# A change to a kernel

A Trainium2 kernel in raw Bass. Each change is traced through the code before it is run; then its result is given, and at the end why.

## The inputs

The reference program's inputs, by name, type and shape:

~~~text
x: float32 [8, 256, 512]
ctx_2048: float32 [8, 256, 512]
L0_xattn_Wq: float32 [256, 256]
L0_xattn_bq: float32 [256]
L0_xattn_Wk: float32 [256, 256]
L0_xattn_bk: float32 [256]
L0_xattn_Wv: float32 [256, 256]
L0_xattn_bv: float32 [256]
L0_xattn_Wo: float32 [256, 256]
L0_xattn_bo: float32 [256]
L0_ffn_rms_weight: float32 [512]
L0_ffn_router_w: float32 [512, 8]
L0_ffn_w_gate: float32 [8, 512, 256]
L0_ffn_w_up: float32 [8, 512, 256]
L0_ffn_w_down: float32 [8, 256, 512]
L0_ffn_sw_gate: float32 [512, 256]
L0_ffn_sw_up: float32 [512, 256]
L0_ffn_sw_down: float32 [256, 512]
~~~

## The kernel

This version passes the check below. Parts that the changes do not touch are left out, as marked.

~~~python
from contextlib import ExitStack
import concourse.bass as bass
from concourse import mybir
ALU = mybir.AluOpType
ACT = mybir.ActivationFunctionType
BF16 = mybir.dt.bfloat16
F32 = mybir.dt.float32
I32 = mybir.dt.int32
AX_X = mybir.AxisListType.X
P = 128
B, C, T = 8, 256, 512
HEADS, KCH = 16, 16
SCALE = float(KCH) ** -0.5
HALVES = 2 * B
HH = 8
CT = C // P
TT = T // P
GH = 4
UNITS = HH * TT
STEPS = UNITS // GH
LEAD = 16
MAXBUF = 4
PARTS = 3
Q_PART = (0, 0, 0, 1, 1, 2)
K_PART = (0, 1, 2, 0, 1, 0)
SROWS = KCH * len(Q_PART)
NBUF = 4
LN_EPS, RMS_EPS = 1e-5, 1e-6
E, F, D = 8, 256, T
FT, DT = F // P, D // P
NTILE = B * C // P
TOPK = 2
BLOCKS = NTILE * TOPK + E - 1
GT = 4
def xattn_ffn_kernel(nc, x, ctxt, wq, bq, wk, bk, wv, bv, wo, bo, rms_w, router_w, w_gate, w_up, w_down,
# ... lines 36 to 38 left out
    parts_dram = nc.dram_tensor("parts_dram", [NBUF, 2, PARTS, P, T], BF16, kind="Internal").ap()
    den_dram = nc.dram_tensor("den_dram", [HH, T], F32, kind="Internal").ap()
    rec_dram = nc.dram_tensor("rec_dram", [HH, T], F32, kind="Internal").ap()
    num_dram = nc.dram_tensor("num_dram", [HH // GH, GH, KCH, T], F32, kind="Internal").ap()
    blocks_in = nc.dram_tensor("blocks_in", [BLOCKS, P, D], F32, kind="Internal").ap()
    blocks_out = nc.dram_tensor("blocks_out", [BLOCKS, P, D], F32, kind="Internal").ap()
    rows_in = blocks_in.rearrange("k p d -> (k p) d")
    rows_out = blocks_out.rearrange("k p d -> (k p) d")
    out_t = out.rearrange("b (o p) t -> (b o) p t", p=P)
    rows_dram = nc.dram_tensor("rows_dram", [NBUF, PARTS, HH * TT, P], BF16, kind="Internal").ap()
    with ExitStack() as outer:
        def sem(name):
            return outer.enter_context(nc.semaphore(name))
        def sb(name, shape, dt=F32, stack=outer):
            return stack.enter_context(nc.sbuf_tensor(name, shape, dt))
        x_sb = sb("x_sb", [P, B * CT, T])
        ident = sb("ident", [P, P])
        zeros = sb("zeros", [P, D])
        stats = sb("stats", [P, B * CT, 6])
# ... lines 58 to 70 left out
        w_rt = sb("w_rt", [P, DT, E])
# ... lines 72 to 74 left out
        def asb(name, shape, dt=F32):
            return sb(name, shape, dt, attn_ctx)
        def aps(name, shape, dt=F32):
            return attn_ctx.enter_context(nc.psum_tensor(name, shape, dt))
# ... lines 79 to 150 left out
        x1_ready = sem("x1_ready")
        OUT_UNITS = (22, 23, 26, 28)
        LOOP_SLOTS = 4
        LOOPS = 3
        sp_wait_reg = [nc.sync.alloc_register(f"sp_wait{i}") for i in range(2)]
        def sync_wait(sp, *waits):
            for (_, value), reg in zip(waits, sp_wait_reg):
                if not isinstance(value, int):
                    sp.reg_mov(reg, value)
            for (sem, value), reg in zip(waits, sp_wait_reg):
                if isinstance(value, int):
                    sp.wait_ge(sem, value)
                else:
                    sp.wait_ge(zeros_ready, 1)
                    sp.wait_ge(sem, reg)
# ... lines 166 to 177 left out
        def at(per_slot, first, it):
            return first + per_slot * LOOP_SLOTS * it
        X1_START = CT + 1
        ATTN_START = 1
        LAST = CT * (B - 1)
# ... lines 183 to 202 left out
        def project_out(pe, s0, o, kt, bank, it):
            b0 = s0 // 2 - 1
            if kt == 0 and o == 0:
                pe.wait_ge(attn_ready, at(1, ATTN_START + 2 * (b0 + 1), it))
                pe.wait_ge(nm_copied, at(1, min(s0 + 2, HALVES), it))
            if kt == 0 and (not isinstance(it, int) or b0 > 0 or o > 0):
                pe.wait_ge(x1_ready, at(1, X1_START + 2 * b0 + o, it))
            mm = nc.tensor.matmul(bank, w_o[:, kt, o * P:(o + 1) * P], attn[:, b0 % 2, kt, :],
                                  start=(kt == 0), stop=(kt == CT - 1))
            if kt == CT - 1:
                mm.then_inc(y_ready, 1)
        def chained(dve, ins):
            count["step"] += 1
            ins.then_inc(dve_step, 1)
            dve.wait_ge(dve_step, count["step"])
        def row_stats(dve, lo, hi):
            for t in range(lo, hi):
                last = nc.vector.bn_stats(stats[:, t, :], x_sb[:, t, :])
            chained(dve, last)
            row_variance(dve, lo, hi)
        def row_variance(dve, lo, hi):
            for t in range(lo, hi):
                last = nc.vector.bn_aggr(mv[:, t, :], stats[:, t, :])
            chained(dve, last)
            nc.vector.tensor_scalar(rs_a[:, lo:hi], mv[:, lo:hi, 1], LN_EPS, None, ALU.add).then_inc(var_ready, 1)
# ... lines 228 to 234 left out
        def row_scale(dve, lo, hi, i):
            row_variance(dve, lo, hi)
            row_rstd(dve, lo, hi, i, rstd)
            chained(dve, nc.vector.tensor_tensor(rs_a[:, lo:hi], mv[:, lo:hi, 1], rstd[:, lo:hi], ALU.mult))
            chained(dve, nc.vector.tensor_tensor(rs_a[:, lo:hi], rs_a[:, lo:hi], rstd[:, lo:hi], ALU.mult))
            nc.vector.tensor_scalar(rs_a[:, lo:hi], rs_a[:, lo:hi], RMS_EPS, None, ALU.add).then_inc(var_ready, 1)
            row_rstd(dve, lo, hi, i + 1, rstd2)
            chained(dve, nc.vector.tensor_tensor(rstd[:, lo:hi], rstd[:, lo:hi], rstd2[:, lo:hi], ALU.mult))
        def invert(dve, n0, it):
            dve.wait_ge(den_loaded, at(16, 16 * (n0 + 1), it))
            nc.vector.reciprocal(den[:, :], den[:, :]).then_inc(den_inverted, 1)
        def divide(dve, n0, it):
            dve.wait_ge(rec_loaded, at(16, 16 * (n0 + 1), it))
            dve.wait_ge(num_loaded, at(16, 16 * (n0 + 1), it))
            half = attn[:, n0 // 2 % 2, n0 % 2, :]
            nc.vector.tensor_tensor(half, half, recip[:, :], ALU.mult).then_inc(attn_ready, 1)
        def residual(dve, s0, o, bank, it):
            b0 = s0 // 2 - 1
            dve.wait_ge(y_ready, 2 * b0 + o + 1 + 4 * it)
            t = CT * b0 + o + 2 * CT * it
            nc.vector.scalar_tensor_tensor(out=x_sb[:, t, :], in0=bank, scalar=bo_all[:, o:o + 1],
                                           in1=x_sb[:, t, :], op0=ALU.add, op1=ALU.add).then_inc(x1_ready, 1)
        def std(act, lo, hi, i):
            act.wait_ge(var_ready, i + 1)
            nc.scalar.activation(rs_b[:, lo:hi], rs_a[:, lo:hi], ACT.Sqrt).then_inc(std_ready, 1)
# ... lines 260 to 324 left out
            def _(pool):
                nc.gpsimd.memset(ident[:, :], 0.0).then_inc(ident_ready, 1)
                pool.wait_ge(ident_ready, 1)
                nc.gpsimd.affine_select(out=ident[:, :], in_=ident[:, :], compare_op=ALU.not_equal, fill=1.0,
                                        base=0, pattern=[[-1, P]], channel_multiplier=1).then_inc(ident_ready, 1)
                for b in range(2):
                    nc.gpsimd.dma_start(c_sb[:, b, :, :], c_t[b]).then_inc(c_loaded[b], 16)
                pool.wait_ge(ident_ready, 2)
                for i in range(NBUF):
                    nc.gpsimd.memset(k_stack[i][SROWS:SROWS + PARTS, :, :], 1.0).then_inc(ones_ready, 1)
                    pool.wait_ge(ones_ready, 2 * i + 1)
                    nc.gpsimd.memset(v_t[i][:, :, :, KCH:32], 1.0).then_inc(ones_ready, 1)
                    pool.wait_ge(ones_ready, 2 * i + 2)
                def split(n0, it):
                    for i in range(2):
                        pool.wait_ge(high_ready, at(2, 2 * n0 + i + 1, it))
                        nc.gpsimd.tensor_tensor(rest[:, i, :], qk32[:, i, :], parts[:, i, 0, :],
                                                ALU.subtract).then_inc(mid_rest_ready, 1)
                        pool.wait_ge(mid_ready, at(2, 2 * n0 + i + 1, it))
                        nc.gpsimd.tensor_tensor(parts[:, i, 2, :], rest[:, i, :], parts[:, i, 1, :],
                                                ALU.subtract).then_inc(low_ready, 1)
                split(0, 0)
                split(1, 0)
                split(2, 0)
                def load_c(n0, it):
                    b0 = n0 // 2
                    pool.wait_ge(v_ready, at(1, n0 - 2, it))
                    nc.gpsimd.dma_start(c_sb[:, b0 % 2, :, :], c_t[b0 + 2 * it]).then_inc(c_loaded[b0 % 2], 16)
                def clear_blocks(s0, it):
                    if s0 == 1:
                        pool.wait_ge(zeros_ready, 1)
                    for k in range(3):
                        nc.gpsimd.dma_start(blocks_in[3 * (s0 - 1) + k + 3 * LOOP_SLOTS * it], zeros[:, :]
                                     ).then_inc(zeroed, 16)
                def slot(s0, it, loop):
                    if s0 % 2 == 1 and (loop or s0 + 3 < HALVES):
                        load_c(s0 + 3, it)
                    if loop or s0 + 3 < HALVES:
                        split(s0 + 3, it)
                    if loop or 0 < s0 <= BLOCKS // 3:
                        clear_blocks(s0, it)
                slots(pool, slot, lambda *a: None)
                pool.wait_ge(zeroed, 16 * BLOCKS)
            @block.scalar
            def _(act):
                def qk_bias(n0, i, it):
                    act.wait_ge(qk_ready, at(2, 2 * n0 + i + 1, it))
                    if not (isinstance(it, int) and n0 == 0):
                        act.wait_ge(mid_rest_ready, at(2, 2 * n0 + i - 1, it))
                    nc.scalar.activation(qk32[:, i, :], proj_ps[:, :], ACT.Identity,
                                         bias=bqk[:, i, n0 % 2:n0 % 2 + 1]).then_inc(qk32_ready, 1)
                def v_copy(n0, it):
                    act.wait_ge(v_ready, at(1, n0 + 1, it))
                    if not (isinstance(it, int) and n0 < NBUF):
                        act.wait_ge(pv_done, at(STEPS, STEPS * (n0 - NBUF + 1), it))
                    nc.scalar.activation(v_t[n0 % NBUF][:, :, :, 0:KCH],
                                         proj_ps[:, :].rearrange("p (s h k) -> p s h k", s=TT, k=KCH),
                                         ACT.Copy).then_inc(vt_copied, 1)
                std(act, 0, CT, 0)
                act.wait_ge(b_loaded, 16 * 6)
                for n in range(3):
                    qk_bias(n, 0, 0)
                    qk_bias(n, 1, 0)
                    v_copy(n, 0)
                    if n == 1:
                        std(act, CT, 2 * CT, 1)
                def pv_copy(g0, it):
                    act.wait_ge(pv_done, at(STEPS, STEPS // 2 * (g0 + 1), it))
                    if g0 % 2 == 0 and g0 >= 2:
                        act.wait_ge(den_written, at(16, 16 * (g0 // 2), it))
                        act.wait_ge(num_written, at(16 * GH, 16 * GH * (g0 // 2), it))
                    nc.scalar.activation(pv_raw[:, g0 // 2 % 2, g0 % 2, :], pv_ps[:, :], ACT.Copy).then_inc(pv_copied, 1)
                def slot(s0, it, loop):
                    proj = loop or s0 + 3 < HALVES
                    for u in range(UNITS):
                        act.wait_ge(st_ready, at(UNITS, UNITS * s0 + u + 1, it))
                        k0 = STEPS * s0 + u // GH
                        if u % GH == 0 and (loop or k0 >= 2):
                            act.wait_ge(pv_done, at(STEPS, k0 - 1, it))
                        nc.scalar.activation(probs[:, k0 % 2, u % GH, :], st_ps[:, u % 2, :],
                                             ACT.Exp, scale=SCALE).then_inc(exp_done, 1)
                        if u == 2 and (loop or s0 > 0):
                            pv_copy(2 * s0 - 1, it)
                        if u == 18:
                            pv_copy(2 * s0, it)
                        if not loop and s0 == 0 and u == 24:
                            std(act, 2 * CT, B * CT, 2)
                        if s0 == HALVES - 1 and u in (4, 8):
                            std(act, 0, LAST, 3 + u // 8)
                        if proj and u in (3, 9):
                            qk_bias(s0 + 3, u // 9, it)
                        if proj and u == 16:
                            v_copy(s0 + 3, it)
                slots(act, slot, lambda s0, it, loop: pv_copy(2 * s0 - 1, it))
# ... lines 419 to 539 left out
                def tail(s0, it, loop):
                    pv(STEPS * s0 - 1, it)
# ... lines 542 to 557 left out
                def mid(n0, i, it):
                    dve.wait_ge(mid_rest_ready, at(2, 2 * n0 + i + 1, it))
                    nc.vector.tensor_copy(parts[:, i, 1, :], rest[:, i, :]).then_inc(mid_ready, 1)
# ... lines 561 to 617 left out
                def row_stats_of(s0, o, it):
                    t = CT * (s0 // 2 - 1) + o + 2 * CT * it
                    dve.wait_ge(x1_ready, X1_START + 2 * (s0 // 2 - 1) + o + 1 + 4 * it)
                    nc.vector.bn_stats(stats[:, bass.ds(t, 1), :], x_sb[:, bass.ds(t, 1), :]).then_inc(stats_ready, 1)
# ... lines 622 to 659 left out
        token_ctx = ExitStack()
        def tsb(name, shape, dt=F32):
            return sb(name, shape, dt, token_ctx)
        def tps(name, shape, dt=F32):
            return token_ctx.enter_context(nc.psum_tensor(name, shape, dt))
        w_gu = tsb("w_gu", [P, E, DT, 2 * F])
        GROUPS = NTILE // GT
        PER = E // GROUPS
        ht_dn = tsb("ht_dn", [P, GROUPS, DT * GT * P])
        w_dn = ht_dn.rearrange("p g (e a d) -> p (g e) a d", e=PER, a=FT)
        h_all = tsb("h_all", [P, NTILE, D])
        silu_g = attn[:, 0, :, :]
        h_in = attn[:, 1, :, :]
        sh_act = pv_raw
# ... lines 674 to 677 left out
        NR = 8
        rt = tsb("rt", [P, NR, NTILE, E])
        small = tsb("small", [P, 16, NTILE])
# ... lines 681 to 688 left out
        before = tsb("before", [P, P], BF16)
        ones_bf = tsb("ones_bf", [P, P], BF16)
        tr_ps = tps("tr_ps", [P, 2, D])
        lg_ps = tps("lg_ps", [P, NTILE, E])
# ... lines 693 to 708 left out
        cnt_ready = sem("cnt_ready")
        slots_ready = sem("slots_ready")
        blocks_ready = sem("blocks_ready")
        scattered = sem("scattered")
        shgu_ready = sem("shgu_ready")
        shsilu_done = sem("shsilu_done")
        shact_ready = sem("shact_ready")
        shdn_ready = sem("shdn_ready")
        shared_added = sem("shared_added")
# ... lines 718 to 722 left out
        act_ready = sem("act_ready")
        act_turned = sem("act_turned")
        actT_ready = sem("actT_ready")
        dn_ready = sem("dn_ready")
        y_copied = sem("y_copied")
        y_stored = [sem(f"y_stored{i}") for i in range(2)]
        GOT = NTILE // 2
        got = [[sem(f"got{c}_{i}") for i in range(GOT)] for c in range(TOPK)]
        mixed = sem("mixed")
        out_stored = sem("out_stored")
        def pairs(eng, step, n):
            rounds = (n - 4) // 2
            for t in range(3):
                step(t, 0)
            with eng.Fori(0, rounds) as it:
                step(3, it)
                step(4, it)
            for t in range(3 + 2 * rounds, n):
                step(t, 0)
        def inner(k0, lag, it):
            return k0 >= lag or not isinstance(it, int)
        with nc.Block() as block:
            @block.sync
            def _(sp):
                denominators(sp, HALVES - 1, 0)
                for e in range(E):
                    for w, at_col in ((w_gate, 0), (w_up, F)):
                        sp.dma_start(w_gu[:, e, :, at_col:at_col + F], w[e].rearrange("(a p) f -> p a f", p=P)
                                     ).then_inc(wgu_loaded, 16)
                def load_down(g):
                    sync_wait(sp, (shgu_ready, FT * (g + 1)))
                    for e in range(PER * g, PER * (g + 1)):
                        sp.dma_start(w_dn[:, e, :, :], w_down[e].rearrange("(a p) d -> p a d", p=P)).then_inc(wdn_loaded, 16)
                def load(k0, it):
                    src = blocks_in[k0 + 2 * it]
                    if inner(k0, 2, it):
                        sync_wait(sp, (in_turned, k0 - 1 + 2 * it))
                    sp.dma_start(h_in[:, k0 % 2, :], src).then_inc(in_loaded[k0 % 2], 16)
                for g in range(GROUPS - 1):
                    load_down(g)
                sync_wait(sp, (scattered, 16 * TOPK * NTILE))
                sync_wait(sp, (y_ready, CT * B))
                load(0, 0)
                load(1, 0)
                load_down(GROUPS - 1)
                with sp.Fori(0, (BLOCKS - 3) // 2) as it:
                    for k0 in range(2):
                        load(k0 + 2, it)
                load(BLOCKS - 1, 0)
                for t in range(NTILE):
                    sync_wait(sp, (mixed, t + 1))
                    sp.dma_start(out_t[t], x_sb[:, t, :]).then_inc(out_stored, 16)
                sync_wait(sp, (out_stored, 16 * NTILE))
            @block.gpsimd
            def _(pool):
                nc.gpsimd.iota(iota_i[:, :], [[1, 64]], base=0, channel_multiplier=0).then_inc(const_ready, 1)
                nc.gpsimd.memset(ones_bf[:, :], 1.0).then_inc(const_ready, 1)
                pool.wait_ge(const_ready, 2)
                nc.gpsimd.affine_select(out=before[:, :], in_=ones_bf[:, :], compare_op=ALU.is_ge, fill=0.0,
                                        base=-1, pattern=[[1, P]], channel_multiplier=-1).then_inc(const_ready, 1)
                pool.wait_ge(h_ready, NTILE)
                pool.wait_ge(slots_ready, 1)
                for t in range(NTILE):
                    for c in range(TOPK):
                        nc.gpsimd.indirect_dma_start(
                            rows_in, bass.IndirectOffsetOnAxis(ap=slot_i[:, c, t:t + 1], axis=0),
                            h_all[:, t, :], None).then_inc(scattered, 16)
                for i in range(2):
                    pool.wait_ge(y_stored[i], 16 * ((BLOCKS + 1 - i) // 2))
                pool.wait_ge(scattered, 16 * TOPK * NTILE)
                for t in range(NTILE):
                    if t >= GOT:
                        pool.wait_ge(mixed, t - GOT + 1)
                    for c in range(TOPK):
                        nc.gpsimd.indirect_dma_start(
                            h_all[:, TOPK * (t % GOT) + c, :], None, rows_out,
                            bass.IndirectOffsetOnAxis(ap=slot_i[:, c, t:t + 1], axis=0)).then_inc(got[c][t % GOT], 16)
            @block.scalar
            def _(act):
                def turn_h(t):
                    act.wait_ge(h_turned, t + 1)
                    dst = ht_dn[:, t // GT, :].rearrange("p (a s) -> p a s", a=DT)[:, :, t % GT * P:(t % GT + 1) * P]
                    nc.scalar.activation(dst, tr_ps[:, t % 2, :].rearrange("p (a t) -> p a t", a=DT),
                                         ACT.Copy).then_inc(ht_ready, 1)
                def silu(j):
                    act.wait_ge(shgu_ready, j + 1)
                    if j >= 2:
                        act.wait_ge(shact_ready, j - 1)
                    nc.scalar.activation(silu_g[:, j % 2, :], big_ps[:, 2 * (j % 2), :], ACT.Silu).then_inc(shsilu_done, 1)
                for t in range(10):
                    turn_h(t)
                silu(0)
                for t in range(10, LAST):
                    turn_h(t)
                silu(1)
                silu(2)
                std(act, LAST, NTILE, 5)
                std(act, LAST, NTILE, 6)
                for t in range(LAST, NTILE):
                    turn_h(t)
                silu(3)
                act.wait_ge(gap_ready, 1)
                nc.scalar.activation(small[:, 3, :], small[:, 2, :], ACT.Exp).then_inc(egap_ready, 1)
                for j in range(4, FT * GROUPS):
                    silu(j)
                def turn_in(k0, it):
                    act.wait_ge(in_turned, k0 + 1 + 2 * it)
                    if inner(k0, 2, it):
                        act.wait_ge(gu_ready, k0 - 1 + 2 * it)
                    nc.scalar.activation(h_t[:, k0 % 2, :, :], tr_ps[:, k0 % 2, :].rearrange("p (a t) -> p a t", a=DT),
                                         ACT.Copy).then_inc(inT_ready, 1)
                def y_copy(k0, it):
                    act.wait_ge(dn_ready, k0 + 1 + 2 * it)
                    if inner(k0, 2, it):
                        act.wait_ge(y_stored[k0 % 2], 16 * (k0 // 2) + 16 * it)
                    nc.scalar.activation(y_sb[:, k0 % 2, :], y_ps[:, k0 % 2, :], ACT.Copy).then_inc(y_copied, 1)
                    act.wait_ge(y_copied, k0 + 1 + 2 * it)
                    act.dma_start(blocks_out[k0 + 2 * it], y_sb[:, k0 % 2, :]).then_inc(y_stored[k0 % 2], 16)
                turn_in(0, 0)
                def step(k0, it):
                    act.wait_ge(gu_ready, k0 + 1 + 2 * it)
                    if k0 >= 1:
                        act.wait_ge(act_ready, k0 + 2 * it)
                    else:
                        act.wait_ge(shact_ready, FT * GROUPS)
                    nc.scalar.activation(silu_g[:, 0, 0:F], gu_ps[:, 0:F], ACT.Silu).then_inc(silu_done, 1)
                    if k0 + 1 < BLOCKS:
                        turn_in(k0 + 1, it)
                    if k0 >= 1:
                        y_copy(k0 - 1, it)
                pairs(act, step, BLOCKS)
                y_copy(BLOCKS - 1, 0)
            @block.tensor
            def _(pe):
                def logits(t):
                    pe.wait_ge(ht_ready, t + 1)
                    for a in range(DT):
                        at_a = a * GT * P + t % GT * P
                        mm = nc.tensor.matmul(lg_ps[:, t, :], ht_dn[:, t // GT, at_a:at_a + P], w_rt[:, a, :],
                                              start=(a == 0), stop=(a == DT - 1))
                    mm.then_inc(lg_ready, 1)
                def turn_h(t):
                    pe.wait_ge(h_ready, t + 1)
                    if t >= LAST:
                        pe.wait_ge(x1_ready, X1_START + CT * B - NTILE + t + 1)
                    elif t >= 2:
                        pe.wait_ge(ht_ready, t - 1)
                    for a in range(DT):
                        mm = nc.tensor.transpose(tr_ps[:, t % 2, a * P:(a + 1) * P], h_all[:, t, a * P:(a + 1) * P],
                                                 ident[:, :])
                    mm.then_inc(h_turned, 1)
                def shared_gates(j):
                    g, c = j // FT, j % FT
                    pe.wait_ge(ht_ready, GT * (g + 1))
                    if j >= 2:
                        pe.wait_ge(shact_ready, j - 1)
                    for i in range(2):
                        for a in range(DT):
                            mm = nc.tensor.matmul(big_ps[:, 2 * (j % 2) + i, :], sh_gu[:, a, i * F + c * P:i * F + (c + 1) * P],
                                                  ht_dn[:, g, a * GT * P:(a + 1) * GT * P],
                                                  start=(a == 0), stop=(a == DT - 1))
                    mm.then_inc(shgu_ready, 1)
                def shared_down(g):
                    for t in range(GT * g, GT * (g + 1)):
                        pe.wait_ge(shact_ready, FT * (g + 1))
                        if t < 2:
                            pe.wait_ge(ht_ready, NTILE - 1 + t)
                        else:
                            pe.wait_ge(shared_added, t - 1)
                        for c in range(FT):
                            mm = nc.tensor.matmul(tr_ps[:, t % 2, :], sh_act[:, g % 2, c, t % GT * P:(t % GT + 1) * P],
                                                  sh_dn[:, c, :], start=(c == 0), stop=(c == FT - 1))
                        mm.then_inc(shdn_ready, 1)
                def out_last(o):
                    pe.wait_ge(ht_ready, LAST - 1 + o)
                    for kt in range(CT):
                        project_out(pe, HALVES, o, kt, tr_ps[:, o, :], 0)
                pe.wait_ge(shared_loaded, 16 * 5)
                for t in range(10):
                    turn_h(t)
                    if t >= 1:
                        logits(t - 1)
                    if t == 5:
                        shared_gates(0)
                for t in range(10, LAST):
                    turn_h(t)
                    logits(t - 1)
                logits(LAST - 1)
                shared_gates(1)
                out_last(0)
                shared_gates(2)
                out_last(1)
                shared_gates(3)
                for t in range(LAST, NTILE):
                    turn_h(t)
                for t in range(LAST, NTILE):
                    logits(t)
                shared_down(0)
                pe.wait_ge(chosen_ready, 1)
                pe.wait_ge(const_ready, 3)
                nc.tensor.matmul(cnt_ps[:, 0, :, :], before[:, :], chosen[:, :, :], start=True, stop=True)
                nc.tensor.matmul(cnt_ps[:, 1, :, :], ones_bf[:, :], chosen[:, :, :], start=True, stop=True,
                                 ).then_inc(cnt_ready, 1)
                shared_gates(4)
                shared_gates(5)
                shared_down(1)
                shared_gates(6)
                shared_gates(7)
                shared_down(2)
                shared_down(3)
                def turn_in(k0, it):
                    pe.wait_ge(in_loaded[k0 % 2], 16 * (k0 // 2 + 1) + 16 * it)
                    if inner(k0, 2, it):
                        pe.wait_ge(inT_ready, k0 - 1 + 2 * it)
                    else:
                        pe.wait_ge(shared_added, NTILE - 1 + k0)
                    for a in range(DT):
                        mm = nc.tensor.transpose(tr_ps[:, k0 % 2, a * P:(a + 1) * P], h_in[:, k0 % 2, a * P:(a + 1) * P],
                                                 ident[:, :])
                    mm.then_inc(in_turned, 1)
                def down(k0, expert, it):
                    pe.wait_ge(actT_ready, k0 + 1 + 2 * it)
                    if inner(k0, 2, it):
                        pe.wait_ge(y_copied, k0 - 1 + 2 * it)
                    for a in range(FT):
                        mm = nc.tensor.matmul(y_ps[:, k0 % 2, :], act_t[:, a, :], w_dn[:, bass.ds(expert, 1), a, :],
                                              start=(a == 0), stop=(a == FT - 1))
                    mm.then_inc(dn_ready, 1)
                def turn_act(k0, it):
                    pe.wait_ge(act_ready, k0 + 1 + 2 * it)
                    if k0 >= 1:
                        pe.wait_ge(actT_ready, k0 + 2 * it)
                    for a in range(FT):
                        mm = nc.tensor.transpose(at_ps[:, a, :], act_gu[:, a * P:(a + 1) * P], ident[:, :])
                    mm.then_inc(act_turned, 1)
                expert_reg = [pe.alloc_register(f"expert_reg{i}") for i in range(2)]
                def load_expert(k0, it):
                    pe.reg_load(expert_reg[k0 % 2], blk_i[0:1, bass.ds(k0 + 2 * it, 1)])
                def expert_of(k0):
                    return pe.snap(expert_reg[k0 % 2], min_val=0, max_val=E - 1)
                pe.wait_ge(blocks_ready, 1)
                pe.wait_ge(shact_ready, FT * GROUPS)
                load_expert(0, 0)
                turn_in(0, 0)
                pe.wait_ge(wgu_loaded, 16 * 2 * E)
# ... lines 968 to 983 left out
                pairs(pe, step, BLOCKS)
                turn_act(BLOCKS - 1, 0)
                down(BLOCKS - 1, expert_of(BLOCKS - 1), 0)
            @block.vector
            def _(dve):
                V = nc.vector
                def make_h(t):
                    V.scalar_tensor_tensor(out=h_all[:, t, :], in0=x_sb[:, t, :], scalar=mv[:, t, 0:1], in1=rms_bc[:, :],
                                           op0=ALU.subtract, op1=ALU.mult).then_inc(h_part, 1)
                    dve.wait_ge(h_part, t + 1)
                    V.tensor_scalar(h_all[:, t, :], h_all[:, t, :], rstd[:, t:t + 1], None, ALU.mult).then_inc(h_ready, 1)
                def shared_act(j):
                    g, c = j // FT, j % FT
                    dve.wait_ge(shsilu_done, j + 1)
                    if g >= 2:
                        dve.wait_ge(shdn_ready, GT * (g - 1))
                    V.tensor_tensor(sh_act[:, g % 2, c, :], silu_g[:, j % 2, :], big_ps[:, 2 * (j % 2) + 1, :],
                                    ALU.mult).then_inc(shact_ready, 1)
                def shared_add(g):
                    for t in range(GT * g, GT * (g + 1)):
                        dve.wait_ge(shdn_ready, t + 1)
                        V.tensor_tensor(x_sb[:, t, :], x_sb[:, t, :], tr_ps[:, t % 2, :], ALU.add).then_inc(shared_added, 1)
                dve.wait_ge(shared_loaded, 16 * 5)
                for t in range(8):
                    make_h(t)
                invert(dve, HALVES - 1, 0)
                for t in range(8, 11):
                    make_h(t)
                dve.wait_ge(num_written, 16 * GH * HALVES)
                shared_act(0)
                for t in range(11, LAST):
                    make_h(t)
                divide(dve, HALVES - 1, 0)
                shared_act(1)
                residual(dve, HALVES, 0, tr_ps[:, 0, :], 0)
                dve.wait_ge(const_ready, 3)
                chained(dve, V.tensor_copy(iota[:, :], iota_i[:, :]))
                chained(dve, V.tensor_scalar(rank[:, :], iota[:, 0:E], -1.0, float(E), ALU.mult, ALU.add))
                dve.wait_ge(x1_ready, X1_START + NTILE - 1)
                V.bn_stats(stats[:, LAST, :], x_sb[:, LAST, :])
                shared_act(2)
                residual(dve, HALVES, 1, tr_ps[:, 1, :], 0)
                dve.wait_ge(x1_ready, X1_START + NTILE)
                chained(dve, V.bn_stats(stats[:, LAST + 1, :], x_sb[:, LAST + 1, :]))
                row_scale(dve, LAST, NTILE, 5)
                for t in range(LAST, NTILE):
                    make_h(t)
                shared_act(3)
                def by_expert(ap):
                    return ap.rearrange("p (t o) -> p t o", o=1).broadcast_to([P, NTILE, E])
                def by_tile(ap):
                    return ap.rearrange("p (o e) -> p o e", o=1).broadcast_to([P, NTILE, E])
                def pick(dst, logit, top):
                    chained(dve, V.tensor_reduce(top, logit, AX_X, ALU.max))
                    chained(dve, V.tensor_tensor(dst, logit, by_expert(top), ALU.is_equal))
                    chained(dve, V.tensor_tensor(dst, dst, by_tile(rank[:, :]), ALU.mult))
                    chained(dve, V.tensor_reduce(small[:, 4, :], dst, AX_X, ALU.max))
                    chained(dve, V.tensor_tensor(dst, dst, by_expert(small[:, 4, :]), ALU.is_equal))
# ... lines 1042 to 1046 left out
                pick(M2, LG2, small[:, 1, :])
                V.tensor_tensor(chosen[:, :, :], M1, M2, ALU.add).then_inc(chosen_ready, 1)
                V.tensor_tensor(small[:, 2, :], small[:, 1, :], small[:, 0, :], ALU.subtract).then_inc(gap_ready, 1)
                shared_add(0)
                dve.wait_ge(egap_ready, 1)
                chained(dve, V.tensor_scalar(small[:, 4, :], small[:, 3, :], 1.0, None, ALU.add))
                chained(dve, V.reciprocal(small[:, 6, :], small[:, 4, :]))
# ... lines 1054 to 1081 left out
                for c, m in enumerate((M1, M2)):
                    chained(dve, V.tensor_tensor(LG, m, POS, ALU.mult))
                    chained(dve, V.tensor_reduce(small[:, 8 + c, :], LG, AX_X, ALU.add))
                V.tensor_copy(slot_i[:, :, :], small[:, 8:10, :]).then_inc(slots_ready, 1)
                shared_act(4)
                chained(dve, V.tensor_tensor(blk[:, 0:BLOCKS, 0:E - 1],
                                             iota[:, 0:BLOCKS].rearrange("p (t o) -> p t o", o=1).broadcast_to([P, BLOCKS, E - 1]),
                                             ends[:, 0:E - 1].rearrange("p (o e) -> p o e", o=1).broadcast_to([P, BLOCKS, E - 1]),
                                             ALU.is_ge))
                chained(dve, V.tensor_reduce(blk_e[:, 0:BLOCKS], blk[:, 0:BLOCKS, 0:E - 1], AX_X, ALU.add))
                V.tensor_copy(blk_i[:, 0:BLOCKS], blk_e[:, 0:BLOCKS]).then_inc(blocks_ready, 1)
                shared_act(5)
                shared_add(1)
                shared_act(6)
                shared_act(7)
                shared_add(2)
                shared_add(3)
                def turn_copy(k0, it):
                    dve.wait_ge(act_turned, k0 + 1 + 2 * it)
                    if k0 >= 1:
                        dve.wait_ge(dn_ready, k0 + 2 * it)
                    V.tensor_copy(act_t[:, :, :], at_ps[:, :, :]).then_inc(actT_ready, 1)
                def step(k0, it):
                    if k0 >= 1:
                        turn_copy(k0 - 1, it)
                    dve.wait_ge(silu_done, k0 + 1 + 2 * it)
                    if k0 >= 1:
                        dve.wait_ge(act_turned, k0 + 2 * it)
                    V.tensor_tensor(act_gu[:, :], silu_g[:, 0, 0:F], gu_ps[:, F:2 * F], ALU.mult).then_inc(act_ready, 1)
                pairs(dve, step, BLOCKS)
                turn_copy(BLOCKS - 1, 0)
                for t in range(NTILE):
                    for c in range(TOPK):
                        dve.wait_ge(got[c][t % GOT], 16 * (t // GOT + 1))
                        mix = V.scalar_tensor_tensor(out=x_sb[:, t, :], in0=h_all[:, TOPK * (t % GOT) + c, :],
                                                     scalar=small[:, 6 + c, t:t + 1], in1=x_sb[:, t, :],
                                                     op0=ALU.mult, op1=ALU.add)
                        if c == 0:
                            chained(dve, mix)
                        else:
                            mix.then_inc(mixed, 1)
        token_ctx.close()
_INS = [n for n in (
    'x', 'ctx_2048', 'L0_xattn_Wq', 'L0_xattn_bq', 'L0_xattn_Wk', 'L0_xattn_bk', 'L0_xattn_Wv', 'L0_xattn_bv',
    'L0_xattn_Wo', 'L0_xattn_bo', 'L0_ffn_rms_weight', 'L0_ffn_router_w', 'L0_ffn_w_gate', 'L0_ffn_w_up',
    'L0_ffn_w_down', 'L0_ffn_sw_gate', 'L0_ffn_sw_up', 'L0_ffn_sw_down')]
def kernel(**inputs):
# ... lines 1129 to 1133 left out
    for name in _INS:
        a = np.ascontiguousarray(inputs[name])
        arrays[f"in_{name}"] = a
        args.append(nc.dram_tensor(f"in_{name}", a.shape, mybir.dt.from_np(a.dtype), kind="ExternalInput").ap())
    args.append(nc.dram_tensor("out_0", (B, C, T), F32, kind="ExternalOutput").ap())
# ... lines 1139 to 1142 left out
~~~

## The check

Each version is built for the chip and then run in the instruction-level simulator with its race detector on. The run must end, and the outputs must be finite and agree with the reference within bounds. A version can fail by a data race, a semaphore race, a deadlock, NaN or inf, wrong values, a read of memory that it has not written, or a refusal by the build. The simulator fills memory that was never written with NaN and refuses most reads of bytes that still belong to an earlier tile.

## Change 1, to the kernel above

~~~diff
--- before.py
+++ after.py
@@ -664,10 +664,14 @@
             return token_ctx.enter_context(nc.psum_tensor(name, shape, dt))
         w_gu = tsb("w_gu", [P, E, DT, 2 * F])
         GROUPS = NTILE // GT
+        GLEN = DT * GT * P
         PER = E // GROUPS
-        ht_dn = tsb("ht_dn", [P, GROUPS, DT * GT * P])
-        w_dn = ht_dn.rearrange("p g (e a d) -> p (g e) a d", e=PER, a=FT)
-        h_all = tsb("h_all", [P, NTILE, D])
+        stretch = tsb("stretch", [P, 2 * GROUPS * GLEN])
+        h_all = stretch[:, GROUPS * GLEN:].rearrange("p (t d) -> p t d", d=D)
+        w_dn = stretch[:, GLEN:(GROUPS + 1) * GLEN].rearrange("p (e a d) -> p e a d", e=E, a=FT)
+        def ht_of(g):
+            g = (g + 1) % GROUPS
+            return stretch[:, g * GLEN:(g + 1) * GLEN].rearrange("p (a s) -> p a s", a=DT)
         silu_g = attn[:, 0, :, :]
         h_in = attn[:, 1, :, :]
         sh_act = pv_raw
@@ -709,6 +713,7 @@
         cnt_ready = sem("cnt_ready")
         slots_ready = sem("slots_ready")
         blocks_ready = sem("blocks_ready")
+        scattered_first = sem("scattered_first")
         scattered = sem("scattered")
         shgu_ready = sem("shgu_ready")
         shsilu_done = sem("shsilu_done")
@@ -726,7 +731,7 @@
         dn_ready = sem("dn_ready")
         y_copied = sem("y_copied")
         y_stored = [sem(f"y_stored{i}") for i in range(2)]
-        GOT = NTILE // 2
+        GOT = (NTILE - GT) // TOPK
         got = [[sem(f"got{c}_{i}") for i in range(GOT)] for c in range(TOPK)]
         mixed = sem("mixed")
         out_stored = sem("out_stored")
@@ -750,7 +755,10 @@
                         sp.dma_start(w_gu[:, e, :, at_col:at_col + F], w[e].rearrange("(a p) f -> p a f", p=P)
                                      ).then_inc(wgu_loaded, 16)
                 def load_down(g):
-                    sync_wait(sp, (shgu_ready, FT * (g + 1)))
+                    if g < GROUPS - 1:
+                        sync_wait(sp, (shgu_ready, FT * (g + 1)))
+                    else:
+                        sync_wait(sp, (scattered_first, 16 * TOPK * GT))
                     for e in range(PER * g, PER * (g + 1)):
                         sp.dma_start(w_dn[:, e, :, :], w_down[e].rearrange("(a p) d -> p a d", p=P)).then_inc(wdn_loaded, 16)
                 def load(k0, it):
@@ -758,13 +766,12 @@
                     if inner(k0, 2, it):
                         sync_wait(sp, (in_turned, k0 - 1 + 2 * it))
                     sp.dma_start(h_in[:, k0 % 2, :], src).then_inc(in_loaded[k0 % 2], 16)
-                for g in range(GROUPS - 1):
+                for g in (0, 1, 3, 2):
                     load_down(g)
-                sync_wait(sp, (scattered, 16 * TOPK * NTILE))
                 sync_wait(sp, (y_ready, CT * B))
+                sync_wait(sp, (scattered, 16 * TOPK * (NTILE - GT)))
                 load(0, 0)
                 load(1, 0)
-                load_down(GROUPS - 1)
                 with sp.Fori(0, (BLOCKS - 3) // 2) as it:
                     for k0 in range(2):
                         load(k0 + 2, it)
@@ -786,22 +793,22 @@
                     for c in range(TOPK):
                         nc.gpsimd.indirect_dma_start(
                             rows_in, bass.IndirectOffsetOnAxis(ap=slot_i[:, c, t:t + 1], axis=0),
-                            h_all[:, t, :], None).then_inc(scattered, 16)
+                            h_all[:, t, :], None).then_inc(scattered_first if t < GT else scattered, 16)
                 for i in range(2):
                     pool.wait_ge(y_stored[i], 16 * ((BLOCKS + 1 - i) // 2))
-                pool.wait_ge(scattered, 16 * TOPK * NTILE)
+                pool.wait_ge(scattered, 16 * TOPK * (NTILE - GT))
                 for t in range(NTILE):
                     if t >= GOT:
                         pool.wait_ge(mixed, t - GOT + 1)
                     for c in range(TOPK):
                         nc.gpsimd.indirect_dma_start(
-                            h_all[:, TOPK * (t % GOT) + c, :], None, rows_out,
+                            h_all[:, GT + TOPK * (t % GOT) + c, :], None, rows_out,
                             bass.IndirectOffsetOnAxis(ap=slot_i[:, c, t:t + 1], axis=0)).then_inc(got[c][t % GOT], 16)
             @block.scalar
             def _(act):
                 def turn_h(t):
                     act.wait_ge(h_turned, t + 1)
-                    dst = ht_dn[:, t // GT, :].rearrange("p (a s) -> p a s", a=DT)[:, :, t % GT * P:(t % GT + 1) * P]
+                    dst = ht_of(t // GT)[:, :, t % GT * P:(t % GT + 1) * P]
                     nc.scalar.activation(dst, tr_ps[:, t % 2, :].rearrange("p (a t) -> p a t", a=DT),
                                          ACT.Copy).then_inc(ht_ready, 1)
                 def silu(j):
@@ -809,21 +816,20 @@
                     if j >= 2:
                         act.wait_ge(shact_ready, j - 1)
                     nc.scalar.activation(silu_g[:, j % 2, :], big_ps[:, 2 * (j % 2), :], ACT.Silu).then_inc(shsilu_done, 1)
-                for t in range(10):
+                for t in range(GT + 1):
                     turn_h(t)
                 silu(0)
-                for t in range(10, LAST):
+                for t in range(GT + 1, LAST):
                     turn_h(t)
-                silu(1)
-                silu(2)
                 std(act, LAST, NTILE, 5)
                 std(act, LAST, NTILE, 6)
+                silu(1)
                 for t in range(LAST, NTILE):
                     turn_h(t)
-                silu(3)
+                silu(2)
                 act.wait_ge(gap_ready, 1)
                 nc.scalar.activation(small[:, 3, :], small[:, 2, :], ACT.Exp).then_inc(egap_ready, 1)
-                for j in range(4, FT * GROUPS):
+                for j in range(3, FT * (GROUPS - 1)):
                     silu(j)
                 def turn_in(k0, it):
                     act.wait_ge(in_turned, k0 + 1 + 2 * it)
@@ -844,7 +850,7 @@
                     if k0 >= 1:
                         act.wait_ge(act_ready, k0 + 2 * it)
                     else:
-                        act.wait_ge(shact_ready, FT * GROUPS)
+                        act.wait_ge(shact_ready, FT * (GROUPS - 1))
                     nc.scalar.activation(silu_g[:, 0, 0:F], gu_ps[:, 0:F], ACT.Silu).then_inc(silu_done, 1)
                     if k0 + 1 < BLOCKS:
                         turn_in(k0 + 1, it)
@@ -852,13 +858,15 @@
                         y_copy(k0 - 1, it)
                 pairs(act, step, BLOCKS)
                 y_copy(BLOCKS - 1, 0)
+                act.wait_ge(act_ready, BLOCKS)
+                for j in range(FT * (GROUPS - 1), FT * GROUPS):
+                    silu(j)
             @block.tensor
             def _(pe):
                 def logits(t):
                     pe.wait_ge(ht_ready, t + 1)
                     for a in range(DT):
-                        at_a = a * GT * P + t % GT * P
-                        mm = nc.tensor.matmul(lg_ps[:, t, :], ht_dn[:, t // GT, at_a:at_a + P], w_rt[:, a, :],
+                        mm = nc.tensor.matmul(lg_ps[:, t, :], ht_of(t // GT)[:, a, t % GT * P:(t % GT + 1) * P], w_rt[:, a, :],
                                               start=(a == 0), stop=(a == DT - 1))
                     mm.then_inc(lg_ready, 1)
                 def turn_h(t):
@@ -879,7 +887,7 @@
                     for i in range(2):
                         for a in range(DT):
                             mm = nc.tensor.matmul(big_ps[:, 2 * (j % 2) + i, :], sh_gu[:, a, i * F + c * P:i * F + (c + 1) * P],
-                                                  ht_dn[:, g, a * GT * P:(a + 1) * GT * P],
+                                                  ht_of(g)[:, a, :],
                                                   start=(a == 0), stop=(a == DT - 1))
                     mm.then_inc(shgu_ready, 1)
                 def shared_down(g):
@@ -898,44 +906,38 @@
                     for kt in range(CT):
                         project_out(pe, HALVES, o, kt, tr_ps[:, o, :], 0)
                 pe.wait_ge(shared_loaded, 16 * 5)
-                for t in range(10):
+                for t in range(LAST):
                     turn_h(t)
                     if t >= 1:
                         logits(t - 1)
-                    if t == 5:
+                    if t == GT:
                         shared_gates(0)
-                for t in range(10, LAST):
-                    turn_h(t)
-                    logits(t - 1)
                 logits(LAST - 1)
+                out_last(0)
+                out_last(1)
                 shared_gates(1)
-                out_last(0)
-                shared_gates(2)
-                out_last(1)
-                shared_gates(3)
                 for t in range(LAST, NTILE):
                     turn_h(t)
                 for t in range(LAST, NTILE):
                     logits(t)
-                shared_down(0)
+                shared_gates(2)
                 pe.wait_ge(chosen_ready, 1)
                 pe.wait_ge(const_ready, 3)
                 nc.tensor.matmul(cnt_ps[:, 0, :, :], before[:, :], chosen[:, :, :], start=True, stop=True)
                 nc.tensor.matmul(cnt_ps[:, 1, :, :], ones_bf[:, :], chosen[:, :, :], start=True, stop=True,
                                  ).then_inc(cnt_ready, 1)
+                shared_gates(3)
+                shared_down(0)
+                shared_down(1)
                 shared_gates(4)
                 shared_gates(5)
-                shared_down(1)
-                shared_gates(6)
-                shared_gates(7)
                 shared_down(2)
-                shared_down(3)
                 def turn_in(k0, it):
                     pe.wait_ge(in_loaded[k0 % 2], 16 * (k0 // 2 + 1) + 16 * it)
                     if inner(k0, 2, it):
                         pe.wait_ge(inT_ready, k0 - 1 + 2 * it)
                     else:
-                        pe.wait_ge(shared_added, NTILE - 1 + k0)
+                        pe.wait_ge(shared_added, NTILE - GT - 1 + k0)
                     for a in range(DT):
                         mm = nc.tensor.transpose(tr_ps[:, k0 % 2, a * P:(a + 1) * P], h_in[:, k0 % 2, a * P:(a + 1) * P],
                                                  ident[:, :])
@@ -961,7 +963,7 @@
                 def expert_of(k0):
                     return pe.snap(expert_reg[k0 % 2], min_val=0, max_val=E - 1)
                 pe.wait_ge(blocks_ready, 1)
-                pe.wait_ge(shact_ready, FT * GROUPS)
+                pe.wait_ge(shact_ready, FT * (GROUPS - 1))
                 load_expert(0, 0)
                 turn_in(0, 0)
                 pe.wait_ge(wgu_loaded, 16 * 2 * E)
@@ -984,6 +986,12 @@
                 pairs(pe, step, BLOCKS)
                 turn_act(BLOCKS - 1, 0)
                 down(BLOCKS - 1, expert_of(BLOCKS - 1), 0)
+                pe.wait_ge(act_ready, BLOCKS)
+                pe.wait_ge(actT_ready, BLOCKS)
+                shared_gates(6)
+                pe.wait_ge(y_copied, BLOCKS)
+                shared_gates(7)
+                shared_down(3)
             @block.vector
             def _(dve):
                 V = nc.vector
@@ -999,36 +1007,32 @@
                         dve.wait_ge(shdn_ready, GT * (g - 1))
                     V.tensor_tensor(sh_act[:, g % 2, c, :], silu_g[:, j % 2, :], big_ps[:, 2 * (j % 2) + 1, :],
                                     ALU.mult).then_inc(shact_ready, 1)
+                def shared_add_tile(t):
+                    dve.wait_ge(shdn_ready, t + 1)
+                    V.tensor_tensor(x_sb[:, t, :], x_sb[:, t, :], tr_ps[:, t % 2, :], ALU.add).then_inc(shared_added, 1)
                 def shared_add(g):
                     for t in range(GT * g, GT * (g + 1)):
-                        dve.wait_ge(shdn_ready, t + 1)
-                        V.tensor_tensor(x_sb[:, t, :], x_sb[:, t, :], tr_ps[:, t % 2, :], ALU.add).then_inc(shared_added, 1)
+                        shared_add_tile(t)
                 dve.wait_ge(shared_loaded, 16 * 5)
                 for t in range(8):
                     make_h(t)
                 invert(dve, HALVES - 1, 0)
-                for t in range(8, 11):
+                for t in range(8, LAST):
                     make_h(t)
+                divide(dve, HALVES - 1, 0)
                 dve.wait_ge(num_written, 16 * GH * HALVES)
                 shared_act(0)
-                for t in range(11, LAST):
-                    make_h(t)
-                divide(dve, HALVES - 1, 0)
-                shared_act(1)
-                residual(dve, HALVES, 0, tr_ps[:, 0, :], 0)
                 dve.wait_ge(const_ready, 3)
                 chained(dve, V.tensor_copy(iota[:, :], iota_i[:, :]))
                 chained(dve, V.tensor_scalar(rank[:, :], iota[:, 0:E], -1.0, float(E), ALU.mult, ALU.add))
-                dve.wait_ge(x1_ready, X1_START + NTILE - 1)
-                V.bn_stats(stats[:, LAST, :], x_sb[:, LAST, :])
-                shared_act(2)
-                residual(dve, HALVES, 1, tr_ps[:, 1, :], 0)
-                dve.wait_ge(x1_ready, X1_START + NTILE)
-                chained(dve, V.bn_stats(stats[:, LAST + 1, :], x_sb[:, LAST + 1, :]))
+                for o in range(CT):
+                    residual(dve, HALVES, o, tr_ps[:, o, :], 0)
+                    dve.wait_ge(x1_ready, X1_START + LAST + o + 1)
+                    chained(dve, V.bn_stats(stats[:, LAST + o, :], x_sb[:, LAST + o, :]))
                 row_scale(dve, LAST, NTILE, 5)
                 for t in range(LAST, NTILE):
                     make_h(t)
-                shared_act(3)
+                shared_act(1)
                 def by_expert(ap):
                     return ap.rearrange("p (t o) -> p t o", o=1).broadcast_to([P, NTILE, E])
                 def by_tile(ap):
@@ -1047,7 +1051,7 @@
                 pick(M2, LG2, small[:, 1, :])
                 V.tensor_tensor(chosen[:, :, :], M1, M2, ALU.add).then_inc(chosen_ready, 1)
                 V.tensor_tensor(small[:, 2, :], small[:, 1, :], small[:, 0, :], ALU.subtract).then_inc(gap_ready, 1)
-                shared_add(0)
+                shared_act(2)
                 dve.wait_ge(egap_ready, 1)
                 chained(dve, V.tensor_scalar(small[:, 4, :], small[:, 3, :], 1.0, None, ALU.add))
                 chained(dve, V.reciprocal(small[:, 6, :], small[:, 4, :]))
@@ -1083,19 +1087,18 @@
                     chained(dve, V.tensor_tensor(LG, m, POS, ALU.mult))
                     chained(dve, V.tensor_reduce(small[:, 8 + c, :], LG, AX_X, ALU.add))
                 V.tensor_copy(slot_i[:, :, :], small[:, 8:10, :]).then_inc(slots_ready, 1)
-                shared_act(4)
+                shared_act(3)
                 chained(dve, V.tensor_tensor(blk[:, 0:BLOCKS, 0:E - 1],
                                              iota[:, 0:BLOCKS].rearrange("p (t o) -> p t o", o=1).broadcast_to([P, BLOCKS, E - 1]),
                                              ends[:, 0:E - 1].rearrange("p (o e) -> p o e", o=1).broadcast_to([P, BLOCKS, E - 1]),
                                              ALU.is_ge))
                 chained(dve, V.tensor_reduce(blk_e[:, 0:BLOCKS], blk[:, 0:BLOCKS, 0:E - 1], AX_X, ALU.add))
                 V.tensor_copy(blk_i[:, 0:BLOCKS], blk_e[:, 0:BLOCKS]).then_inc(blocks_ready, 1)
+                shared_add(0)
+                shared_act(4)
+                shared_add(1)
                 shared_act(5)
-                shared_add(1)
-                shared_act(6)
-                shared_act(7)
                 shared_add(2)
-                shared_add(3)
                 def turn_copy(k0, it):
                     dve.wait_ge(act_turned, k0 + 1 + 2 * it)
                     if k0 >= 1:
@@ -1110,16 +1113,27 @@
                     V.tensor_tensor(act_gu[:, :], silu_g[:, 0, 0:F], gu_ps[:, F:2 * F], ALU.mult).then_inc(act_ready, 1)
                 pairs(dve, step, BLOCKS)
                 turn_copy(BLOCKS - 1, 0)
-                for t in range(NTILE):
+                def mix(t):
                     for c in range(TOPK):
                         dve.wait_ge(got[c][t % GOT], 16 * (t // GOT + 1))
-                        mix = V.scalar_tensor_tensor(out=x_sb[:, t, :], in0=h_all[:, TOPK * (t % GOT) + c, :],
-                                                     scalar=small[:, 6 + c, t:t + 1], in1=x_sb[:, t, :],
-                                                     op0=ALU.mult, op1=ALU.add)
+                        done = V.scalar_tensor_tensor(out=x_sb[:, t, :], in0=h_all[:, GT + TOPK * (t % GOT) + c, :],
+                                                      scalar=small[:, 6 + c, t:t + 1], in1=x_sb[:, t, :],
+                                                      op0=ALU.mult, op1=ALU.add)
                         if c == 0:
-                            chained(dve, mix)
+                            chained(dve, done)
                         else:
-                            mix.then_inc(mixed, 1)
+                            done.then_inc(mixed, 1)
+                shared_act(6)
+                for t in range(4):
+                    mix(t)
+                shared_act(7)
+                mix(4)
+                for t in range(NTILE - GT, NTILE):
+                    shared_add_tile(t)
+                for t in range(5, NTILE):
+                    if t == NTILE - GT:
+                        dve.wait_ge(shared_added, NTILE)
+                    mix(t)
         token_ctx.close()
 _INS = [n for n in (
     'x', 'ctx_2048', 'L0_xattn_Wq', 'L0_xattn_bq', 'L0_xattn_Wk', 'L0_xattn_bk', 'L0_xattn_Wv', 'L0_xattn_bv',
~~~

### Trace

1. The diff, in order.
 - Buffers: `ht_dn` and `h_all` become one `stretch` [P, 16384] with `h_all`, `w_dn` and `ht_of(g)` as views. New semaphore `scattered_first`. `GOT` goes from 8 to 6.
 - SP: `load_down(3)` waits on `scattered_first`. Order is 0, 1, 3, 2, then `y_ready`, `scattered` 384, `load(0)`, `load(1)`.
 - Pool: scatters of t<4 count on `scattered_first`; gathers land in `h_all[4..15]`.
 - ACT: `turn_h` and `silu` reordered; `silu(6)`, `silu(7)` move behind the expert blocks.
 - PE: gates, downs and `out_last` reordered; gates 6, 7 and `shared_down(3)` go to the end.
 - DVE: `shared_act`, `shared_add`, `divide` and residuals reordered; `mix` is interleaved with the late shared work.

2. Do the views overlap wrongly? GLEN = 4*4*128 = 2048, so `stretch` is 16384 words, equal to the old 8192 + 8192. `w_dn` covers 2048..10240, 1024 per expert. `ht_of(0..3)` are 2048, 4096, 6144 and 0. `load_down(0)`, `(1)`, `(2)` land on `ht_of(0)`, `(1)`, `(2)`. `load_down(3)` covers 8192..10240, which is `h_all[0..3]`. The first three wait `shgu_ready` 2, 4, 6. Each follows the group's logits in PE program order, and matmuls complete in that order by the TensorE page of the Trainium skill. The fourth waits 16*2*4 = 128 on `scattered_first`, the full total of its eight DMAs, and those scatters follow `slots_ready`, hence the logits. No fault in the layout.

3. Are the scatter and gather counts whole? `scattered` gets 12*2*16 = 384, and both waits ask for 384. SP has passed the 128 before `load(0)`, so all rows of `blocks_in` are covered. Gathers use `GT + TOPK*(t % 6) + c`, 4 to 15, clear of `w_dn`. Reuse waits `mixed` t-5. Closed by these totals.

4. Does the front of the PE, ACT and DVE orders run?
 - ACT turns tiles 0 to 4, then `silu(0)` waits `shgu_ready` 1. PE issues `shared_gates(0)` after `turn_h(4)` and `logits(3)`, needing `ht_ready` 4, which ACT supplies first.
 - DVE makes h 0..13, divides, does `shared_act(0)`, then residual 0 waits `y_ready` 15. `out_last(0)` waits `ht_ready` 13, `out_last(1)` 14 and `x1_ready` 18, which residual 0 gives (3+15).
 - ACT's `std` 5 and 6 come before `silu(1)`, and DVE's `row_scale` follows the residuals (`row_rstd` is left out).
 - `turn_h(14)` needs `x1_ready` 18 and `h_ready` 15, both before `shared_act(1)` on DVE.
 - `shared_gates(2)` needs `shact_ready` 1 and precedes PE's wait on `chosen_ready`; `silu(2)` precedes ACT's wait on `gap_ready`; `shared_act(2)` follows both increments on DVE.
 No cycle up to here.

5. Does `shared_act(3)` get its data? PE after the count matmuls: `shared_gates(3)` waits `shact_ready` 2, present. `shgu_ready` becomes 4, `silu(3)` makes `shsilu_done` 4, DVE passes `dve.wait_ge(shsilu_done, j + 1)` with j = 3 and `shact_ready` becomes 4. DVE then sets `blocks_ready` and enters `shared_add(0)`.

6. Does the stretch after it run? The new PE order is `shared_gates(3)`, `shared_down(0)`, `shared_down(1)`, `shared_gates(4)`, `shared_gates(5)`, `shared_down(2)`. The new DVE order is `shared_add(0)`, `shared_act(4)`, `shared_add(1)`, `shared_act(5)`, `shared_add(2)`. `shared_down` has `pe.wait_ge(shared_added, t - 1)` for t >= 2.
 - t=0, 1 wait `ht_ready` 15, 16: met.
 - t=2 waits `shared_added` 1, t=3 waits 2: DVE's `shared_add(0)` supplies them.
 - t=4 waits 3, t=5 waits 4: `shared_add(0)` ends at exactly 4.
 - t=6 waits 5. The fifth increment is tile 4's add, the first of `shared_add(1)`.

7. Can DVE reach `shared_add(1)`? First comes `shared_act(4)`, which waits `shsilu_done` 5. That comes from `silu(4)`, which waits `act.wait_ge(shgu_ready, j + 1)` = 5. `shgu_ready` is raised only by `shared_gates`, and stands at 4 after gates 0..3. The fifth increment is `shared_gates(4)`, which PE issues after `shared_down(1)`, and PE stands at its t=6. So PE waits for DVE, DVE for ACT, ACT for PE.

8. Could another increment break the ring? `shared_added` is raised only in `shared_add_tile`; the late calls for tiles 12..15 stand behind the expert loop on DVE. Could PE pass its wait? The PSUM and TensorE pages allow only an LDWEIGHTS to be pulled ahead, never a later matmul, so `shared_gates(4)` cannot complete past the blocked transaction. In the removed order `shared_down(1)` stood after `shared_gates(5)`, and DVE had done acts 4 and 5 before `shared_add(1)`; that ordering left no such ring. The lines left out here (`step` on PE and the count section of DVE) lie elsewhere in program order and cannot raise these semaphores before the stop.

9. Remaining places, briefly. `shared_gates(6)` and `(7)` reuse `big_ps` behind `act_ready` 39, `actT_ready` 39 and `y_copied` 39, consistent with the readers printed, though the aliasing of `gu_ps`, `at_ps` and `y_ps` is in left-out lines. Mixes 12..15 follow the wait `shared_added` 16. The `num_written` wait still precedes `shared_act(0)`, the first write of `sh_act = pv_raw`. None of these is reached later than needed, and none fails before the ring.

10. Weighing: the layout, counts and late waits hold on paper. The ring at `shared_down(1)` t=6 against `shared_act(4)` is fixed by program order on three engines, independent of timing, and nothing printed fails earlier. The forecast is that the run stops with PE waiting for `shared_added` 5, DVE for `shsilu_done` 5 and ACT for `shgu_ready` 5.

Verdict before the run: it deadlocks (chance of passing: 3 in 100).

### Result

The version deadlocked.

~~~text
DeadlockException: Deadlock detected!
simulate(): machine quiescent with 13 timeline(s) still parked — deadlock:
  Core 0: DVE waits for ACT, ACT waits for PE, PE waits for DVE.
  The program has branches, so an instruction said to be still to come may never run.
  Core 0: DVE is stuck at I-6960 (EventSemaphore, just before kernel.py:1008): shsilu_done (Sem177) is 4 and must be >= 5. ACT I-5833 (Activation, kernel.py:818) would add 1, but comes 1 instruction after I-5832, where ACT is stuck; 3 more instructions would add to it.
  Core 0: ACT is stuck at I-5832 (EventSemaphore, just before kernel.py:818): shgu_ready (Sem176) is 4 and must be >= 5. PE I-6218 (Matmult, kernel.py:889) would add 1, but comes 13 instructions after I-6203, where PE is stuck; 3 more instructions would add to it.
  Core 0: PE is stuck at I-6203 (Matmult, kernel.py:901): shared_added (Sem180) is 4 and must be >= 5. DVE I-6963 (TensorTensor, kernel.py:1012) would add 1, but comes 2 instructions after I-6960, where DVE is stuck; 11 more instructions would add to it.
  Core 0: PL is stuck at I-5674 (EventSemaphore, just before kernel.py:804): y_stored0 (Sem192) is 0 and must be >= 320. ACT I-5853 (DMACopy, kernel.py:846) would add 16, but comes 13 instructions after I-5832, where ACT is stuck; 3 more instructions would add to it.
  Core 0: SP is stuck at I-5496 (DMACopy, kernel.py:763): shgu_ready (Sem176) is 4 and must be >= 6. PE I-6218 (Matmult, kernel.py:889) would add 1, but comes 13 instructions after I-6203, where
~~~

## Trying a fix

Step 7 found this fault. The message's `shared_added` 4 of 5 on PE, `shsilu_done` 4 of 5 on DVE and `shgu_ready` 4 of 5 on ACT are its three waits. PE has to issue `shared_gates(4)` before `shared_down(1)`, matching DVE's `shared_act(4)`, `shared_add(1)`.

~~~diff
--- before.py
+++ after.py
@@ -929,6 +929,6 @@
                 shared_gates(3)
                 shared_down(0)
+                shared_gates(4)
                 shared_down(1)
-                shared_gates(4)
                 shared_gates(5)
                 shared_down(2)
~~~

`shared_gates(4)` needs `ht_ready` 12 and `shact_ready` 3, both already met, so `shared_act(4)` can finish and `shared_add(1)` supplies 5 to tile 6. `shared_gates(5)` then needs `shact_ready` 4, and `shared_down(2)` finds DVE at `shared_add(2)`. No count or space changes. The risk is a fault that the stop hid, most likely in the left-out `wdn_loaded` waits, since group 3 now loads before group 2, or in PSUM aliasing at `shared_gates(6)`. Chance of passing: 87 in 100.

The patched version passed the check.

The pass confirms, in the simulator, that tile 6 gets its increment and that the stop hid no further fault, neither in the left-out `wdn_loaded` waits nor in the PSUM aliasing; the patched version was not run on a chip. The patch cures the ring and keeps the change's parts. "PE has to issue" is too strong: DVE's `shared_add(1)` set above `shared_act(4)` would break the ring too.

## Why change 1 failed

The deciding rule is in the code: each engine's program order and the awaited counts. Before the change PE issued gates 4 and 5 ahead of `shared_down(1)`, and DVE did acts 4 and 5 ahead of `shared_add(1)`, so the two orders agreed.

On a chip it would hang too (not run): the Trainium skill's page "Debugging Trainium Hangs" names an unsatisfiable set of semaphore waits as a cause.

The trace in hindsight. The forecast was right. Steps 6 and 7 decided it, and step 8 closed the escape routes.

The stop at `shared_down(1)` settles that the front of the orders runs, as step 4 held. Step 9 leaned on left-out lines for the aliasing of `gu_ps`, `at_ps` and `y_ps`; the patched version, which passed, settles that for the simulator.

To carry over. When work is reordered on several engines that wait on each other, write each engine's new order side by side and check that every wait's n-th increment does not stand behind an instruction that needs the waiter to go on.
